# Two transformer layers with linear attention, causal attention and routed experts

A Trainium2 kernel in raw Bass, and a series of changes to it. Each change is traced through the code, then its result is given.

Sixteen sequences of 512 tokens pass through a layer with linear attention and a gated feed-forward, then a layer with rotary causal attention and an expert network over sorted tokens. `stages` builds one time-sorted list of (name, batch, index) entries, and each compute engine walks that list and runs the entries in its own `share`. Named semaphores order the engines, and `bank` and `score_banks` make PE wait for the freed count that `banks(order)` recorded before it reuses a PSUM bank. In the second attention, PE computes row-maximum scores, DVE reduces them, and the negated maxima return as two extra fp16 rows of `m.qp` that meet rows of `BIG` in `m.kp`. ACT exponentiates each score unit into a ring of four entries in `m.pt`, and `value` accumulates the weighted values and their sums in bank `m.PV`.

## The kernel

This version passes the check below. Parts that the changes do not touch are left out, as marked.

~~~python
from contextlib import ExitStack
import numpy as np
import concourse.bass as bass
from concourse import mybir
ALU = mybir.AluOpType
ACT = mybir.ActivationFunctionType
F32 = mybir.dt.float32
F16 = mybir.dt.float16
BF16 = mybir.dt.bfloat16
I32 = mybir.dt.int32
U32 = mybir.dt.uint32
AX_X = mybir.AxisListType.X
P = 128
B, L, D = 16, 512, 128
NT = L // P
H, HD = 16, 8
G = H // 4
MROW = 4 * HD
HP = H // 2
NR0, TOPK, ED = 16, 4, 64
NC = 1 + NR0 * ED // P
KVW = 2 * D + 1 + NR0
E1, F1 = 8, 512
FC = F1 // P
CAP = B * L + P
NTILE = B * NT + E1
RING = 4
SL = 5
U = 4
NTAB = NTILE + U
EPS = 1e-5
EPS_Z = 1e-4
BIG = 256.0
NSENT = 4
VW = 32
SCALE = float(np.sqrt(np.float16(D)))
K_ID, K_NEG, K_BD, K_TRI, K_ONE, K_SINB, K_COSB, K_RC, K_RS, K_SC, K_BH, K_T, K_E, K_J, K_EYE = range(15)
WIDTHS = [P, 4 * P, P, P, P, L, L, L, L, 2 * NT, H, NT, 3 * E1 + 1, NTAB, P // 2]
KO = np.concatenate([[0], np.cumsum(WIDTHS)]).astype(int)
def constants():
    f = np.float32
    t = np.zeros((P, int(KO[-1])), f)
    def put(k, v):
        t[:, KO[k]:KO[k + 1]] = v
    i = np.arange(P)
    put(K_ID, np.eye(P))
    row = i[:, None] % 64 + 64 * np.arange(2)[None, :]
    upper = np.where(i[None, None, :] > row[:, :, None], -1e10, 0.0)
    lower = np.where(i[None, None, :] < row[:, :, None], -1e10, 0.0)
    put(K_NEG, np.stack([upper, lower], 1).reshape(P, 4 * P))
    put(K_EYE, i[:, None] % 64 == np.arange(64)[None, :])
    put(K_BD, (i[:, None] // HD == i[None, :] // HD))
    put(K_BH, (i[:, None] // HD == np.arange(H)[None, :]))
    put(K_T, i[:, None] + P * np.arange(NT)[None, :])
    put(K_TRI, (i[:, None] < i[None, :]))
    put(K_ONE, 1.0)
    idx = (f(np.pi / 2) * np.arange(1, L + 1, dtype=f) / f(L)).astype(f)
    put(K_SINB, np.sin(idx).astype(f)[None, :])
    put(K_COSB, np.cos(idx).astype(f)[None, :])
    sc = np.stack([np.sin(idx).reshape(NT, P).T, np.cos(idx).reshape(NT, P).T], 1).astype(f)
    put(K_SC, sc.reshape(P, 2 * NT))
    inv = (f(1.0) / np.power(f(10000.0), np.arange(0, HD, 2, dtype=f) / f(HD))).astype(f)
    ang = (np.arange(L, dtype=f)[None, :] * inv[(i % HD) // 2][:, None]).astype(f)
    put(K_RC, np.cos(ang))
    put(K_RS, np.sin(ang) * np.where(i % 2 == 0, -1.0, 1.0)[:, None])
    put(K_E, np.concatenate([np.arange(E1) * CAP, E1 - np.arange(E1), np.arange(E1 + 1)])[None, :].astype(f))
    put(K_J, np.arange(NTAB)[None, :])
    return t
MAXIMA = [[(0, 0, 3, 0), (1, 1, 3, 0)], [(0, 2, 3, 0), (1, 3, 3, 0)],
# ... lines 70 to 72 left out
SLOTS = [[(0, 0, 0, 0), (1, 1, 0, 0)], [(0, 2, 0, 0), (1, 3, 0, 0)],
# ... lines 74 to 76 left out
NU = len(MAXIMA)
NS = SL * G
VALUES = {1: (0, 1), 3: (2, 3), 4: (4,)}
def valued(n):
    return 3 * (n // SL) + (1, 1, 2, 2, 3)[n % SL]
LEAD, VLAG = 10, 2
FIRST = [(-47, "stats0", 0), (-46, "norm0", 0), (-45.2, "xnT0", 0)]
FIRST += [(-44.6 + 0.6 * t, "kvr", t) for t in range(NT)] + [(-44.4 + 0.85 * c, "up", c) for c in range(NC)]
FIRST += [(-43.9, "q", 0), (-41.6, "kv", 0), (-42, "route0", 0), (-41, "gate", 0), (-40.3, "attn0", 0), (-39.6, "gT", 0),
          (-38.8, "at0T", 0)]
SECOND = [(-35.6, "gelu", 0)] + [(-34 + 0.9 * c, "down", c) for c in range(NC)]
SECOND += [(-25.9, "x1", 0), (-25.8, "stats1", 0), (-24.8, "norm1", 0), (-23.9, "xnT1", 0), (-22.9, "rope", 0),
           (-22.3, "parts", 0), (-22.2, "rope", 1), (-21.6, "parts", 1), (-20.6, "relay", 0), (-15.4, "v", 0),
           (-20.4, "logits", 0), (-19.8, "route1", 0), (-18.7, "expert", 0), (-17.5, "ranks", 0)]
SECOND += [(-17 + t, "sort", t) for t in range(NT)]
ATTENTION = [(u, "score", u) for u in range(NS)] + [(n - LEAD + 0.1, "max", n) for n in range(G * NU)]
ATTENTION += [((g + 1) * NU - LEAD - 0.6, "mparts", g) for g in range(G)]
ATTENTION += [((g + 1) * NU - LEAD + 0.4, "mrows", g) for g in range(G)]
ATTENTION += [(u + VLAG + 0.2, "value", u) for u in range(NS) if u % SL in VALUES]
ATTENTION += [(10 * i + 9 + VLAG + 0.3, "sums", i) for i in range(2)] + [(10 * i + 10 + VLAG, "heads", i) for i in range(2)]
ATTENTION += [(21 + VLAG, "mT", 0), (22 + VLAG, "out", 0)]
LAST = [(-19.5, "w1", 0), (-4.5, "w2", 0), (-13, "spares", 0)] + [(-12.4 + 1.2 * k, "tables", k) for k in range(6)]
LAST += [(-11, "pads", 0)] + [(-5, "load", n) for n in range(U)]
TILE0, STEP = 0, 1.3
def tile(n):
    return TILE0 + STEP * n
# ... lines 103 to 106 left out
NBETWEEN = sum(tile(n) < max(at for at, *_ in ATTENTION) + 2 * STEP for n in range(NTILE))
def stages():
    out = [(NS * b + at, name, b, i) for b in range(B) for at, name, i in FIRST + SECOND + ATTENTION]
    out += [(NS * (B - 1) + at, name, 0, i) for at, name, i in LAST]
    return [tuple(stage) for _, *stage in sorted(out, key=lambda stage: stage[0])]
FREED = {
# ... lines 113 to 116 left out
TWO = ("attn0", "rope")
# ... lines 118 to 120 left out
    def take():
        at = turns.pop(0)
        if at == held:
            turns.append(at)
            at = turns.pop(0)
        turns.append(at)
        return at
# ... lines 128 to 162 left out
    return work
def once(names):
    return names.split()
SEMS = once(
    "xnT0_mm kvr_mm up_mm q_mm kv_mm attn0_mm gT_mm at0T_mm downs y_mm xnT1_mm logits_mm qk_mm v_mm ranks_mm "
    "m_mm max_mm score_mm pv oT_mm mT_mm out_mm xsT_mm h_mm yo_mm "
    "casts xnT0 up q gT at0T e0 gelu yT xh high vst e1 mrow exp oT mT xsT staged tanh ycopy "
    "mean0 mean1 norm0 norm1 kvr ks kv px gate at0 x1 xl logits rope low onehot base slots mparts sub0 sub1 "
    "max heads x2 tables rowzero silu glu chain final "
    "fills ones var0 var1 rstd0 rstd1 qs gated rotated noaT spare nextspare rows xsorted spare_rows "
    "d_x d_w d_restx d_gate d_gates d_relayq d_relayk d_relayed d_sorted d_w1 d_w2 d_pad d_out"
) + [f"d_xs{u}" for u in range(U)] + [f"d_ys{u}" for u in range(U)] + ["d_y"]
class Memory:
    pass
def place(nc, ctx, io):
    m = Memory()
    def sb(name, shape, dt=F32, where=ctx):
        return where.enter_context(nc.sbuf_tensor(name, shape, dt))
# ... lines 181 to 187 left out
    m.kp = [sb(f"kp{i}", [P, HP, L], F16) for i in range(2)]
    flow = sb("flow", [P, 2 * NT * H * VW + RING * 2 * L])
    m.vst = [flow[:, i * NT * H * VW:(i + 1) * NT * H * VW].rearrange("p (t h c) -> p t h c", t=NT, h=H) for i in range(2)]
    m.pt = flow[:, 2 * NT * H * VW:].rearrange("p (r c) -> p r c", r=RING)
    m.yg = flow[:, :].rearrange("p (t d) -> p t d", d=D)
    m.wo1 = sb("wo1", [P, D])
    m.eyeb = sb("eyeb", [P, P // 2], BF16)
    m.identh = sb("identh", [P, P], F16)
    m.negb = sb("negb", [P, 2, 2, P], BF16)
    m.nm = sb("nm", [P, 2, NT, 4])
    m.mt = sb("mt", [P, 2, NT, 2, P], F16)
    m.nms = sb("nms", [P, NT, 2, 2])
    m.oT = sb("oT", [P, L])
    m.rsum = sb("rsum", [P, NT, 8])
    m.merged = sb("merged", [P, NT, 2, 8, HD])
# ... lines 203 to 277 left out
    m.PS = ctx.enter_context(nc.psum_tensor("PS", [P, 8, L], F32))
    m.relay = [nc.dram_tensor("relay_" + n, [H, k, HD, L], F16, kind="Internal").ap() for n, k in (("q", 2), ("k", 3))]
    m.gate_d = nc.dram_tensor("gate_rows", [NR0, L], F32, kind="Internal").ap()
    m.xs_d = nc.dram_tensor("xs", [(E1 + 1) * CAP, D + 1], F32, kind="Internal").ap()
    m.ys_d = nc.dram_tensor("ys", [B * L + (U + NTILE + 2) * P, D], F32, kind="Internal").ap()
# ... lines 283 to 286 left out
def const(m, i):
    return m.kc[:, int(KO[i]):int(KO[i + 1])]
WS = 3
NW = 13
Q = 4
def tensor_program(nc, m, s, order, work):
    pe = nc.tensor
    ident = const(m, K_ID)
    def bank(stage, n=0):
        i, freed = work[stage][n]
        if freed:
            pe.wait_ge(s[freed[0]], freed[1])
        return m.PS[:, i, :]
    def turn(ps, src, done):
        for t in range(NT):
            ins = pe.transpose(ps[:, t * P:(t + 1) * P], src(t), ident)
        ins.then_inc(s[done], 1)
    def xnT0(b, i):
        pe.wait_ge(s["norm0"], b + 1)
        turn(bank(("xnT0", b, i)), lambda t: m.xn[0][:, t, :], "xnT0_mm")
    def kvr(b, t):
        if t == 0:
            pe.wait_ge(s["xnT0"], b + 1)
        ps = bank(("kvr", b, t))
        pe.matmul(ps[:, 0:KVW], m.xnT[0][:, t * P:(t + 1) * P], m.wkv[:, :], start=True, stop=True).then_inc(s["kvr_mm"], 1)
    def up(b, c):
        ps = bank(("up", b, c))
        pe.matmul(ps, m.up[:, c * P:(c + 1) * P], m.xnT[0][:, :], start=True, stop=True).then_inc(s["up_mm"], 1)
    def q(b, i):
        ps = bank(("q", b, i))
        pe.matmul(ps, m.wq[:, :], m.xnT[0][:, :], start=True, stop=True).then_inc(s["q_mm"], 1)
    def kv(b, i):
        pe.wait_ge(s["ks"], NT * (b + 1))
        ps = bank(("kv", b, i))
        for sc in range(2):
            for t in range(NT):
                ins = pe.matmul(ps[:, sc * 256:sc * 256 + D + 1], m.ks[:, t, sc, :], m.kvr[:, t, D:2 * D + 1],
                                start=(t == 0), stop=(t == NT - 1))
        ins.then_inc(s["kv_mm"], 1)
    def attn0(b, i):
        pe.wait_ge(s["kv"], b + 1)
        pe.wait_ge(s["qs"], b + 1)
        got = [bank(("attn0", b, i), n) for n in range(2)]
        for t in range(NT):
            for sc in range(2):
                ins = pe.matmul(got[t // 2][:, t % 2 * 256:t % 2 * 256 + D + H], m.qs[:, sc, t * P:(t + 1) * P],
                                m.kvm[:, sc, :], start=(sc == 0), stop=(sc == 1))
        ins.then_inc(s["attn0_mm"], 1)
    def gT(b, i):
        pe.wait_ge(s["gate"], b + 1)
        ps = bank(("gT", b, i))
        for t in range(NT):
            ins = pe.transpose(ps[0:NR0, t * P:(t + 1) * P], m.gate[:, t, :], ident)
        ins.then_inc(s["gT_mm"], 1)
    def at0T(b, i):
        pe.wait_ge(s["at0"], b + 1)
        turn(bank(("at0T", b, i)), lambda t: m.at0[:, t, :, :].rearrange("p h d -> p (h d)"), "at0T_mm")
    def down(b, c):
        if c == 0:
            pe.wait_ge(s["at0T"], b + 1)
            pe.wait_ge(s["gelu"], b * (NC // 3) + 1)
            m.acc = bank(("down", b, c))
        else:
            pe.wait_ge(s["gated"], b * (NC - 1) + c)
        pe.matmul(m.acc, m.down[:, c, :], m.hid[:, c, :], start=(c == 0), stop=False)
        if c == NC - 1:
            pe.matmul(m.acc, m.wo[:, :], m.at0T[:, :], start=False, stop=True).then_inc(s["downs"], 1)
    def x1(b, i):
        pe.wait_ge(s["yT"], b + 1)
        turn(bank(("x1", b, i)), lambda t: m.yT[:, t * P:(t + 1) * P], "y_mm")
    def xnT1(b, i):
        pe.wait_ge(s["norm1"], b + 1)
        turn(bank(("xnT1", b, i)), lambda t: m.xn[1][:, t, 0:D], "xnT1_mm")
    def logits(b, i):
        pe.wait_ge(s["xh"], b + 1)
        ps = bank(("logits", b, i))
        for t in range(NT):
            ins = pe.matmul(ps[:, t * E1:(t + 1) * E1], m.xnT[1][:, t * P:(t + 1) * P], m.rw1[:, :], start=True, stop=True)
        ins.then_inc(s["logits_mm"], 1)
    def rope(b, n):
        pe.wait_ge(s["xl"], b + 1)
        for sw in range(2):
            ps = bank(("rope", b, n), sw)
            w = m.qk16[:, (2 * n + sw) * D:(2 * n + sw + 1) * D]
            pe.matmul(ps, w, m.xh, start=True, stop=False)
            pe.matmul(ps, w, m.xl, start=False, stop=True).then_inc(s["qk_mm"], 1)
    def v(b, i):
        ps = bank(("v", b, i))
        for t in range(NT):
            o = ps[:, t * P:(t + 1) * P]
            pe.matmul(o, m.xh[:, t * P:(t + 1) * P], m.v16[:, :], start=True, stop=False)
            ins = pe.matmul(o, m.xl[:, t * P:(t + 1) * P], m.v16[:, :], start=False, stop=True)
        ins.then_inc(s["v_mm"], 1)
# ... lines 380 to 389 left out
    def score_banks(stage):
        i, freed = work[stage][0]
        if freed:
            pe.wait_ge(s[freed[0]], freed[1])
        return m.PS[:, i:i + 2, :]
    def head(tensor, b, h, columns):
        at = 64 * (h % 2)
        return tensor[b % 2][at:at + MROW + 2, h // 2, columns]
    def masks(ps, places, side, done):
        for half in range(2):
            for k in range(2):
                first, last = places[k][0] // P, places[k][-1] // P
                o = ps[:, k, :].rearrange("p (a c) -> p a c", c=P)[:, first:last + 1:max(last - first, 1), 64 * half:64 * half + 64]
                rows = slice(64 * k, 64 * k + 64)
                ins = pe.matmul(o, m.negb[rows, side, half, :],
                                m.eyeb[rows, :].unsqueeze(1).to_broadcast([64, len(places[k]), 64]),
                                start=False, stop=(half == 1), skip_group_check=True)
        ins.then_inc(s[done], 1)
    def maxima(b, i):
        g, n = divmod(i, NU)
        if i == 0:
            pe.wait_ge(s["d_relayed"], 16 * 10 * (b + 1))
        ps = score_banks(("max", b, i))
        for k, h, qt, o in sorted(MAXIMA[n], key=lambda part: part[3]):
            w = (qt + 1) * P
            pe.matmul(ps[:, k, o:o + w], head(m.qp, b, 4 * g + h, slice(qt * P, (qt + 1) * P)),
                      head(m.kp, b, 4 * g + h, slice(0, w)), start=(o == 0), stop=False, skip_group_check=True)
        masks(ps, [[o + qt * P for bank, _, qt, o in MAXIMA[n] if bank == k] for k in range(2)], 1, "max_mm")
    def mrows(b, g):
        pe.wait_ge(s["mparts"], b * G + g + 1)
        ps = bank(("mrows", b, g)).bitcast(F16)
        for x in range(2):
            for t in range(NT):
                ins = pe.transpose(ps[:, x * L + t * P:x * L + (t + 1) * P], m.mt[:, g % 2, t, x, :], m.identh[:, :])
        ins.then_inc(s["m_mm"], 1)
    def scores(b, u):
        g = u // SL
        if u % SL == 0:
            pe.wait_ge(s["mrow"], b * G + g + 1)
        ps = score_banks(("score", b, u))
        for k, j, kt, o in sorted(SLOTS[u % SL], key=lambda part: part[3]):
            h = 4 * g + j
            pe.matmul(ps[:, k, o:o + L - kt * P], head(m.kp, b, h, slice(kt * P, (kt + 1) * P)),
                      head(m.qp, b, h, slice(kt * P, L)), start=(o == 0), stop=False, skip_group_check=True)
        masks(ps, [[o for bank, _, _, o in SLOTS[u % SL] if bank == k] for k in range(2)], 0, "score_mm")
    def value(b, u):
        g = u // SL
        pe.wait_ge(s["exp"], b * NS + u + 1)
        if u == 1:
            pe.wait_ge(s["vst"], b + 1)
        half = b * 2 + g // 2
        if u % (2 * SL) == 1 and half:
            pe.wait_ge(s["oT"], half)
        parts = [(n, *part) for n in VALUES[u % SL] for part in SLOTS[n]]
        for n, k, j, kt, o in sorted(parts, key=lambda part: part[3]):
            r = (b * NS + g * SL + n) % RING
            ins = pe.matmul(m.PS[32 * j:32 * j + 32, m.PV, kt * P:], m.vst[b % 2][:, kt, 4 * g + j, :],
                            m.pt[:, r, k * L + o:k * L + o + L - kt * P],
                            start=(g % 2 == 0 and kt == 0), stop=(kt == NT - 1), skip_group_check=True)
        ins.then_inc(s["pv"], 1)
    def heads(b, i):
        pe.wait_ge(s["oT"], 2 * b + i + 1)
        turn(bank(("heads", b, i)), lambda t: m.oT[:, t * P:(t + 1) * P], "oT_mm")
    def mT(b, i):
        pe.wait_ge(s["heads"], 2 * (b + 1))
        turn(bank(("mT", b, i)), lambda t: m.merged[:, t, :, :, :].rearrange("p a h d -> p (a h d)"), "mT_mm")
    def out(b, i):
        pe.wait_ge(s["mT"], b + 1)
        ps = bank(("out", b, i))
        for t in range(NT):
            ins = pe.matmul(ps[:, t * P:(t + 1) * P], m.mT[:, t * P:(t + 1) * P], m.wo1[:, :], start=True, stop=True)
        ins.then_inc(s["out_mm"], 1)
    def turned(_, n):
        pe.wait_ge(s[f"d_xs{n % U}"], 16 * (n // U + 1))
        ps = bank(("turned", 0, n))
        pe.transpose(ps[:, 0:P], m.xsb[:, n % U, 0:D], ident).then_inc(s["xsT_mm"], 1)
    def hidden(_, n):
        pe.wait_ge(s["staged"], n + 1)
        pe.wait_ge(s["xsT"], n + 1)
        bank(("hidden", 0, n))
        at = work[("hidden", 0, n)][0][0]
        for i in range(2 * FC):
            ins = pe.matmul(m.PS[:, at + i // FC, i % FC * P:(i % FC + 1) * P], m.w1s[:, n % WS, i * P:(i + 1) * P],
                            m.xsT[:, n % 2, :], start=True, stop=True)
        ins.then_inc(s["h_mm"], 1)
# ... lines 475 to 487 left out
    pe.wait_ge(s["d_w"], 16 * NW)
    pe.wait_ge(s["casts"], 1)
    for name, b, i in order:
        if name in share:
            share[name](b, i)
def scalar_program(nc, m, s, order, work):
    act = nc.scalar
    def wk(stage, n=0):
        return m.PS[:, work[stage][n][0], :]
    def xnT0(b, i):
        act.wait_ge(s["xnT0_mm"], b + 1)
        act.copy(m.xnT[0][:, :], wk(("xnT0", b, i))).then_inc(s["xnT0"], 1)
    def up(b, c):
        act.wait_ge(s["up_mm"], b * NC + c + 1)
        if c == 0 and b:
            act.wait_ge(s["downs"], b)
        act.copy(m.hid[:, c, :], wk(("up", b, c))).then_inc(s["up"], 1)
    def q(b, i):
        act.wait_ge(s["q_mm"], b + 1)
        if b:
            act.wait_ge(s["qs"], b)
        act.activation(m.qT[:, :], wk(("q", b, i)), ACT.Relu, bias=m.cols[:, 0:1]).then_inc(s["q"], 1)
    def route0(b, i):
        act.wait_ge(s["sub0"], b + 1)
        act.activation(m.e0[:, :, :], m.e0[:, :, :], ACT.Exp).then_inc(s["e0"], 1)
    def gT(b, i):
        act.wait_ge(s["gT_mm"], b + 1)
        if b:
            act.wait_ge(s["y_mm"], b)
        act.copy(m.gT, wk(("gT", b, i))[0:NR0, :]).then_inc(s["gT"], 1)
    def at0T(b, i):
        act.wait_ge(s["at0T_mm"], b + 1)
        act.copy(m.at0T[:, :], wk(("at0T", b, i))).then_inc(s["at0T"], 1)
    def gelu(b, i):
        act.wait_ge(s["up"], NC * (b + 1))
        for c in range(0, NC, 3):
            act.activation(m.hid[:, c:c + 3, :], m.hid[:, c:c + 3, :], ACT.Gelu).then_inc(s["gelu"], 1)
    def down(b, c):
        if c == NC - 1:
            act.wait_ge(s["downs"], b + 1)
            act.wait_ge(s["d_gate"], 16 * (b + 1))
            act.activation(m.yT[:, :], wk(("down", b, 0)), ACT.Identity, bias=m.cols[:, 1:2]).then_inc(s["yT"], 1)
    def xnT1(b, i):
        act.wait_ge(s["xnT1_mm"], b + 1)
        ps = wk(("xnT1", b, i))
        act.copy(m.xh, ps)
        act.copy(m.xnT[1][:, :], ps).then_inc(s["xh"], 1)
    def parts(b, n):
        act.wait_ge(s["rotated"], 2 * b + n + 1)
        if b:
            act.wait_ge(s["d_relay" + "qk"[n]], 16 * (2 + n) * b)
        act.copy(m.qkh[:, n, :], m.ra[:, :]).then_inc(s["high"], 1)
    def v(b, i):
        act.wait_ge(s["v_mm"], b + 1)
        if b >= 2:
            act.wait_ge(s["pv"], 3 * G * (b - 1))
        for half in range(2):
            src = wk(("v", b, i)).rearrange("p (t h d) -> p t h d", d=32, t=NT)[:, :, half::2, :]
            to = m.vst[b % 2][:, :, :, 16 * half:16 * half + HD].rearrange("p t (g j) d -> p t g j d", j=4)
            ins = act.copy(to[:, :, half::2, :, :], src.rearrange("p t g (j d) -> p t g j d", d=HD))
        ins.then_inc(s["vst"], 1)
    def route1(b, i):
        act.wait_ge(s["sub1"], b + 1)
        act.activation(m.e1[:, :, :], m.e1[:, :, :], ACT.Exp).then_inc(s["e1"], 1)
    def mrows(b, g):
        act.wait_ge(s["m_mm"], b * G + g + 1)
        ps = wk(("mrows", b, g)).bitcast(F16).rearrange("p (x l) -> p x l", x=2)
        for k in range(2):
            at = 64 * k + MROW
            ins = act.copy(m.qp[b % 2][at:at + 2, 2 * g:2 * g + 2, :], ps[at:at + 2, :, :])
        ins.then_inc(s["mrow"], 1)
    def scores(b, u):
        n = b * NS + u
        act.wait_ge(s["score_mm"], n + 1)
        if n >= RING:
            act.wait_ge(s["pv"], valued(n - RING))
        i = work[("score", b, u)][0][0]
        act.activation(m.pt[:, n % RING, :], m.PS[:, i:i + 2, :].rearrange("p k c -> p (k c)"), ACT.Exp,
                       scale=1.0 / SCALE).then_inc(s["exp"], 1)
    def sums(b, i):
        act.wait_ge(s["pv"], 3 * (b * G + 2 * i + 2))
        if b or i:
            act.wait_ge(s["oT_mm"], 2 * b + i)
        act.copy(m.oT[:, :], m.PS[:, m.PV, :]).then_inc(s["oT"], 1)
    def mT(b, i):
        act.wait_ge(s["mT_mm"], b + 1)
        act.copy(m.mT[:, :], wk(("mT", b, i))).then_inc(s["mT"], 1)
    def staged(_, n):
        if n == 0:
            act.wait_ge(s["tables"], 1)
            act.wait_ge(s["d_w1"], 16)
        off = act.value_load(m.ji[0:1, 0, n:n + 1], min_val=0, max_val=(E1 - 1) * 2 * F1)
        if n >= WS:
            act.wait_ge(s["h_mm"], n - WS + 1)
        act.copy(m.w1s[:, n % WS, :], m.w1[:, bass.ds(off, 2 * F1)]).then_inc(s["staged"], 1)
    def turned(_, n):
        act.wait_ge(s["xsT_mm"], n + 1)
        if n >= 2:
            act.wait_ge(s["h_mm"], n - 1)
        act.copy(m.xsT[:, n % 2, :], wk(("turned", 0, n))[:, 0:P]).then_inc(s["xsT"], 1)
    def hidden(_, n):
        act.wait_ge(s["h_mm"], n + 1)
        if n >= 2:
            act.wait_ge(s["silu"], n - 1)
        act.activation(m.tanh[:, n % 2, :], wk(("hidden", 0, n)), ACT.Tanh, scale=0.5).then_inc(s["tanh"], 1)
    def outputs(_, n):
        act.wait_ge(s["yo_mm"], n + 1)
        act.wait_ge(s[f"d_ys{n % U}"], 16 * (n // U + 1))
        act.copy(m.ysb[:, n % U, :], wk(("outputs", 0, n))[:, 0:D]).then_inc(s["ycopy"], 1)
    share = dict(xnT0=xnT0, up=up, q=q, route0=route0, gT=gT, at0T=at0T, gelu=gelu, down=down, xnT1=xnT1, parts=parts,
                 v=v, route1=route1, mrows=mrows, score=scores, sums=sums, mT=mT, staged=staged, turned=turned,
                 hidden=hidden, outputs=outputs)
    act.wait_ge(s["d_w"], 16 * NW)
    act.copy(m.eyeb[:, :], const(m, K_EYE))
    act.copy(m.identh[:, :], const(m, K_ID))
    act.copy(m.negb[:, :, :, :], const(m, K_NEG).rearrange("p (s h c) -> p s h c", s=2, h=2))
    act.copy(m.trib[:, :], const(m, K_TRI))
    act.copy(m.oneb[:, :], const(m, K_ONE))
    act.copy(m.wo1[:, :], m.o16[:, :]).then_inc(s["casts"], 1)
    act.wait_ge(s["fills"], 3)
    for name, b, i in order:
        if name in share:
            share[name](b, i)
def vector_program(nc, m, s, order, work):
    dve = nc.vector
    chain = [0]
    def wk(stage, n=0):
        return m.PS[:, work[stage][n][0], :]
    def alone():
        dve.sem_inc(s["junk"], 1)
    def then(ins):
        chain[0] += 1
        ins.then_inc(s["chain"], 1)
        dve.wait_ge(s["chain"], chain[0])
    def stats(n, b):
        xt = m.X[:, b * NT:(b + 1) * NT, :]
        alone()
        for t in range(NT):
            ins = dve.bn_stats(m.st[:, n, t, :], xt[:, t, :])
        then(ins)
        alone()
        for t in range(NT):
            ins = dve.bn_aggr(m.mv[:, n, t, :], m.st[:, n, t, :])
        ins.then_inc(s[f"mean{n}"], 1)
    def normalize(n, b):
        xt = m.X[:, b * NT:(b + 1) * NT, :]
        dve.wait_ge(s[f"rstd{n}"], b + 1)
        for t in range(NT):
            ins = dve.tensor_scalar(m.xn[n][:, t, 0:D], xt[:, t, :], m.mv[:, n, t, 0:1], m.rstd[:, n, t:t + 1],
                                    ALU.subtract, ALU.mult)
        ins.then_inc(s[f"norm{n}"], 1)
    def stats0(b, i):
        if b == 1:
            dve.wait_ge(s["d_restx"], 16)
        stats(0, b)
    def norm0(b, i):
        if b:
            dve.wait_ge(s["xnT0_mm"], b)
        normalize(0, b)
    def norm1(b, i):
        if b:
            dve.wait_ge(s["xnT1_mm"], b)
            dve.wait_ge(s["d_sorted"], 16 * NT * b)
        normalize(1, b)
# ... lines 652 to 670 left out
    def shifted(src, width, ex, done):
        then(dve.tensor_reduce(m.sm[:, 0, :], src, AX_X, ALU.max))
        dve.tensor_tensor(ex, src, m.sm[:, 0, :].unsqueeze(2).to_broadcast([P, NT, width]),
                          ALU.subtract).then_inc(s[done], 1)
    def shares(ex, width, out):
        then(dve.tensor_reduce(m.sm[:, 1, :], ex, AX_X, ALU.add))
        then(dve.reciprocal(m.sm[:, 2, :], m.sm[:, 1, :]))
        return dve.tensor_tensor(out, ex, m.sm[:, 2, :].unsqueeze(2).to_broadcast([P, NT, width]), ALU.mult)
    def route0(b, i):
        shifted(m.kvr[:, :, 2 * D + 1:], NR0, m.e0[:, :, :], "sub0")
# ... lines 681 to 710 left out
    def x1(b, i):
        xt = m.X[:, b * NT:(b + 1) * NT, :]
        dve.wait_ge(s["y_mm"], b + 1)
        dve.tensor_tensor(xt, xt, wk(("x1", b, i)).rearrange("p (t d) -> p t d", t=NT), ALU.add).then_inc(s["x1"], 1)
    def stats1(b, i):
        dve.wait_ge(s["x1"], b + 1)
        stats(1, b)
    def xnT1(b, i):
        dve.wait_ge(s["xh"], b + 1)
        dve.tensor_tensor(m.xl, wk(("xnT1", b, i)), m.xh, ALU.subtract).then_inc(s["xl"], 1)
    def logits(b, i):
        dve.wait_ge(s["logits_mm"], b + 1)
        dve.tensor_tensor(m.lg1[:, :, :], wk(("logits", b, i))[:, 0:NT * E1].rearrange("p (t e) -> p t e", t=NT),
                          m.rb1[:, :].unsqueeze(1).to_broadcast([P, NT, E1]), ALU.add).then_inc(s["logits"], 1)
    def rope(b, n):
        dve.wait_ge(s["qk_mm"], 2 * (2 * b + n) + 1)
        if n or b:
            dve.wait_ge(s["low"], 2 * b + n)
        dve.tensor_tensor(m.ra[:, :], wk(("rope", b, n), 0), const(m, K_RC), ALU.mult)
        dve.wait_ge(s["qk_mm"], 2 * (2 * b + n) + 2)
        dve.tensor_tensor(m.rb[:, :], wk(("rope", b, n), 1), const(m, K_RS), ALU.mult).then_inc(s["rope"], 1)
    def parts(b, n):
        dve.wait_ge(s["high"], 2 * b + n + 1)
        if b:
            dve.wait_ge(s["d_relay" + "qk"[n]], 16 * (2 + n) * b)
        dve.tensor_tensor(m.qkl[:, n, :], m.ra[:, :], m.qkh[:, n, :], ALU.subtract).then_inc(s["low"], 1)
    def route1(b, i):
        dve.wait_ge(s["logits"], b + 1)
        shifted(m.lg1[:, :, :], E1, m.e1[:, :, :], "sub1")
    def expert(b, i):
        dve.wait_ge(s["e1"], b + 1)
        then(shares(m.e1[:, :, :], E1, m.p1[:, :, :]))
        dve.tensor_reduce(m.s1[:, 3, :], m.p1[:, :, :], AX_X, ALU.max)
# ... lines 744 to 752 left out
        dve.tensor_tensor(m.ohb[:, :, :], first, desc, ALU.is_equal)
        dve.tensor_tensor(m.oh[:, :, :], first, desc, ALU.is_equal).then_inc(s["onehot"], 1)
    def ranks(b, i):
        ps = wk(("ranks", b, i))
        dve.wait_ge(s["ranks_mm"], b + 1)
        dve.wait_ge(s["onehot"], b + 1)
        then(dve.tensor_tensor(m.rk[:, :, :], ps[:, 0:NT * E1].rearrange("p (t e) -> p t e", t=NT),
                               m.base[:, :].unsqueeze(1).to_broadcast([P, NT, E1]), ALU.add))
        dve.tensor_tensor(m.base[:, :], m.base[:, :], ps[:, NT * E1:(NT + 1) * E1], ALU.add).then_inc(s["base"], 1)
        then(dve.tensor_tensor(m.rk[:, :, :], m.rk[:, :, :], m.oh[:, :, :], ALU.mult))
        dve.tensor_scalar(m.token[:, :], m.token[:, :], float(L), None, ALU.add)
# ... lines 764 to 766 left out
        dve.tensor_copy(m.xn[1][:, :, D], m.token[:, :])
        dve.tensor_copy(m.slotu[:, :], m.s1[:, 2, :]).then_inc(s["slots"], 1)
    def maxima(b, i):
        g, n = divmod(i, NU)
        bank = work[("max", b, i)][0][0]
        ps = m.PS[:, bank:bank + 2, :]
        nm = m.nm[:, g % 2, :, :]
        dve.wait_ge(s["max_mm"], b * G * NU + i + 1)
        if n < 2:
            dve.tensor_reduce(nm[:, 3, 2 * n:2 * n + 2], ps, AX_X, ALU.max, negate=True).then_inc(s["max"], 1)
        elif n < 4:
            dve.tensor_reduce(nm[:, 2, 2 * n - 4:2 * n - 2], ps[:, :, 0:3 * P], AX_X, ALU.max, negate=True)
            dve.tensor_reduce(nm[:, 0, 2 * n - 4:2 * n - 2], ps[:, :, 3 * P:], AX_X, ALU.max,
                              negate=True).then_inc(s["max"], 1)
        else:
            dve.tensor_reduce(nm[:, 1, :].rearrange("p (c k) -> p k c", k=2),
                              ps.rearrange("p k (c q) -> p k c q", c=2), AX_X, ALU.max,
                              negate=True).then_inc(s["max"], 1)
    def mparts(b, g):
        n = b * G + g
        dve.wait_ge(s["max"], (n + 1) * NU)
        if n >= 2:
            dve.wait_ge(s["m_mm"], n - 1)
        mt = m.mt[:, g % 2, :, :, :].rearrange("p t x (k r) -> p t x k r", k=2)
        nm = m.nm[:, g % 2, :, :].rearrange("p t (x k) -> p t x k", k=2)
        dve.tensor_scalar(mt[:, :, :, :, MROW], nm, 1.0 / BIG, None, ALU.mult)
        then(dve.tensor_scalar(m.nms[:, :, :, :], nm, 1.0 / BIG, None, ALU.mult))
        dve.tensor_tensor(mt[:, :, :, :, MROW + 1], m.nms[:, :, :, :], mt[:, :, :, :, MROW],
                          ALU.subtract).then_inc(s["mparts"], 1)
    def heads(b, i):
        o = wk(("heads", b, i)).rearrange("p (t h c) -> p t h c", t=NT, h=8)
        dve.wait_ge(s["oT_mm"], 2 * b + i + 1)
        if b or i:
            dve.wait_ge(s["heads"], 2 * b + i)
        then(dve.reciprocal(m.rsum[:, :, :], o[:, :, :, HD]))
        if i == 0 and b:
            dve.wait_ge(s["mT_mm"], b)
        r = m.rsum[:, :, :].unsqueeze(3).to_broadcast([P, NT, 8, HD])
        dve.tensor_tensor(m.merged[:, :, i, :, :], o[:, :, :, 0:HD], r, ALU.mult).then_inc(s["heads"], 1)
    def out(b, i):
        xt = m.X[:, b * NT:(b + 1) * NT, :]
        dve.wait_ge(s["out_mm"], b + 1)
        dve.tensor_tensor(xt, xt, wk(("out", b, i)).rearrange("p (t d) -> p t d", t=NT), ALU.add).then_inc(s["x2"], 1)
    def tables(_, k):
        E = m.kc[:, int(KO[K_E]):int(KO[K_E]) + E1]
# ... lines 812 to 814 left out
        def over_j(v):
            return v.unsqueeze(2).to_broadcast([P, E1 + 1, NTAB])
        if k == 0:
            dve.wait_ge(s["vst"], B)
            dve.wait_ge(s["d_sorted"], 16 * NT * B)
            dve.tensor_copy(ti[:, 0, 0:E1], m.base[:, :]).then_inc(s["rowzero"], 1)
            then(dve.tensor_tensor(tf[:, 0, 0:E1], m.base[:, :], E, ALU.subtract))
            then(dve.tensor_scalar(tf[:, 0, 0:E1], tf[:, 0, 0:E1], float(P - 1), None, ALU.add))
# ... lines 823 to 851 left out
    def hidden(_, n):
# ... lines 853 to 859 left out
        dve.scalar_tensor_tensor(out=m.act1[:, n % 2, :], in0=m.tanh[:, n % 2, :], scalar=0.5, in1=m.PS[:, at + 1, :],
                                 op0=ALU.mult, op1=ALU.mult).then_inc(s["glu"], 1)
    share = dict(stats0=stats0, norm0=norm0, norm1=norm1, kvr=kvr, kv=kv, route0=route0, gate=gate, attn0=attn0, x1=x1,
                 stats1=stats1, xnT1=xnT1, logits=logits, rope=rope, parts=parts, route1=route1, expert=expert,
                 ranks=ranks, max=maxima, mparts=mparts, heads=heads, out=out, tables=tables, hidden=hidden)
    dve.wait_ge(s["d_x"], 16)
    dve.wait_ge(s["fills"], 3)
    started = False
    for name, b, i in order:
# ... lines 869 to 876 left out
    for q in range(Q):
        y, xq = m.yg[:, q * n:(q + 1) * n, :], m.X[:, q * n:(q + 1) * n, :]
        dve.wait_ge(s[f"d_xs{q}"], 16 * (NTILE // U + 2))
        then(dve.tensor_tensor(y, y, m.pmax[:, q * n:(q + 1) * n].unsqueeze(2).to_broadcast([P, n, D]), ALU.mult))
        dve.tensor_tensor(xq, xq, y, ALU.add).then_inc(s["final"], 1)
def pool_program(nc, m, s, order, work):
    pool = nc.gpsimd
    def alone():
        pool.sem_inc(s["junk"], 1)
    def stats(n, b):
        pool.wait_ge(s[f"mean{n}"], b + 1)
        pool.tensor_scalar(m.ve[:, n, :], m.mv[:, n, :, 1], EPS, None, ALU.add).then_inc(s[f"var{n}"], 1)
        pool.wait_ge(s[f"var{n}"], b + 1)
        pool.tensor_tensor(m.rstd[:, n, :], m.ve[:, n, :], m.neghalf[:, :], ALU.pow).then_inc(s[f"rstd{n}"], 1)
    def stats0(b, i):
        stats(0, b)
    def stats1(b, i):
        stats(1, b)
    def q(b, i):
        pool.wait_ge(s["q"], b + 1)
        pool.tensor_tensor(m.qs[:, 0, :], m.qT[:, :], const(m, K_SINB), ALU.mult)
        pool.tensor_tensor(m.qs[:, 1, :], m.qT[:, :], const(m, K_COSB), ALU.mult).then_inc(s["qs"], 1)
    def gelu(b, i):
        pool.wait_ge(s["d_gates"], 32 * (b + 1))
        for c in range(1, NC):
            pool.wait_ge(s["gelu"], b * (NC // 3) + c // 3 + 1)
            pool.tensor_tensor(m.hid[:, c, :], m.hid[:, c, :], m.gates[:, c - 1, :], ALU.mult).then_inc(s["gated"], 1)
    def rope(b, n):
        pool.wait_ge(s["rope"], 2 * b + n + 1)
        pool.tensor_tensor(m.ra[:, :], m.ra[:, :], m.rb[:, :], ALU.add).then_inc(s["rotated"], 1)
    def sort(b, t):
        if t == 0:
            pool.wait_ge(s["slots"], b + 1)
            alone()
        pool.indirect_dma_start(m.xs_d, bass.IndirectOffsetOnAxis(ap=m.slotu[:, t:t + 1], axis=0),
                                m.xn[1][:, t, :], None).then_inc(s["d_sorted"], 16)
    def spares(_, i):
        pool.wait_ge(s["v_mm"], B)
        pool.wait_ge(s["ranks_mm"], B)
        pool.wait_ge(s["d_relayk"], 48 * B)
        pool.tensor_scalar(m.spare[:, :], const(m, K_T)[:, 0:1], float(B * L + U * P + 1), None, ALU.add).then_inc(s["spare"], 1)
        pool.tensor_scalar(m.rowu[:, :], const(m, K_T), float(B * L), None, ALU.add).then_inc(s["spare_rows"], 1)
        pool.wait_ge(s["spare_rows"], 1)
        pool.wait_ge(s["spare"], 1)
        alone()
        for u in range(U):
            pool.indirect_dma_start(m.ys_d, bass.IndirectOffsetOnAxis(ap=m.rowu[:, u:u + 1], axis=0),
                                    m.zeros[:, 0:D], None).then_inc(s[f"d_ys{u}"], 16)
    def rows(_, n):
        u = n % U
        pool.wait_ge(s[f"d_xs{u}"], 16 * (n // U + 1))
        pool.wait_ge(s[f"d_ys{u}"], 16 * (n // U + 1))
        if n:
            pool.wait_ge(s["nextspare"], n)
        pool.tensor_scalar(m.isno[:, :], m.xsb[:, u, D:D + 1], 0.0, m.spare[:, 0:1], ALU.is_lt,
                           ALU.mult).then_inc(s["spare"], 1)
        pool.wait_ge(s["spare"], n + 2)
        pool.tensor_scalar(m.rowu[:, u:u + 1], m.isno[:, :], m.xsb[:, u, D:D + 1], None, ALU.add).then_inc(s["rows"], 1)
        pool.tensor_scalar(m.spare[:, :], m.spare[:, :], float(P), None, ALU.add).then_inc(s["nextspare"], 1)
    def outputs(_, n):
        u = n % U
        pool.wait_ge(s["ycopy"], n + 1)
        pool.wait_ge(s["rows"], n + 1)
        alone()
        pool.indirect_dma_start(m.ys_d, bass.IndirectOffsetOnAxis(ap=m.rowu[:, u:u + 1], axis=0),
                                m.ysb[:, u, :], None).then_inc(s[f"d_ys{u}"], 16)
    share = dict(stats0=stats0, stats1=stats1, q=q, gelu=gelu, rope=rope, sort=sort, spares=spares, rows=rows,
                 outputs=outputs)
    pool.memset(m.neghalf[:, :], -0.5)
    pool.memset(m.zeros[:, 0:D], 0.0)
    pool.memset(m.zeros[:, D:], -1.0)
    pool.memset(m.px[:, :, NR0:], -1.0)
    pool.memset(m.mt[:, :, :, :, :], 0.0)
    for i in range(2):
        pool.memset(m.vst[i][:, :, :, :], 0.0).then_inc(s["fills"], 1)
    pool.wait_ge(s["fills"], 2)
    for i in range(2):
        for half in range(2):
            ones = m.vst[i][:, :, :, 16 * half + HD:16 * half + HD + 1].rearrange("p t (g j) d -> p t g j d", j=4)
            for t in range(NT):
                ins = pool.memset(ones[:, t, half::2, :, :], 1.0)
    ins.then_inc(s["fills"], 1)
    pool.wait_ge(s["fills"], 3)
    for i in range(2):
        for k in range(2):
            pool.memset(m.kp[i][64 * k + MROW:64 * k + MROW + 2, :, :], BIG).then_inc(s["ones"], 1)
            pool.wait_ge(s["ones"], 2 * i + k + 1)
    pool.wait_ge(s["d_w"], 16 * NW)
    for name, b, i in order:
        if name in share:
            share[name](b, i)
def sync_program(nc, m, s, io, order):
    sp = nc.sync
    def gT(b, i):
        sp.wait_ge(s["gT"], b + 1)
        if b:
            sp.wait_ge(s["d_gates"], 32 * b)
        sp.dma_start(m.gate_d, m.gT).then_inc(s["d_gate"], 16)
        sp.wait_ge(s["d_gate"], 16 * (b + 1))
        sp.wait_ge(s["attn0_mm"], b + 1)
        sp.wait_ge(s["gate"], b + 1)
        for i in range(2):
            src = m.gate_d.rearrange("(c i) l -> i c l", i=2)[i].unsqueeze(0).to_broadcast([ED, NC - 1, L])
            sp.dma_start(m.gates[i * ED:(i + 1) * ED, :, :], src).then_inc(s["d_gates"], 16)
    def parts(b, n):
        sp.wait_ge(s["low"], 2 * b + n + 1)
        if b:
            sp.wait_ge(s["d_relayed"], 16 * 10 * b)
        for c, src in enumerate((m.qkh, m.qkl, m.qkh)[:2 + n]):
            sp.dma_start(m.relay[n][:, c, :, :], src[:, n, :]).then_inc(s["d_relay" + "qk"[n]], 16)
# ... lines 987 to 1004 left out
    def w1(_, i):
        sp.wait_ge(s["downs"], B)
        sp.wait_ge(s["gated"], (NC - 1) * B)
        sp.dma_start(m.w1, io["w1"]).then_inc(s["d_w1"], 16)
    def w2(_, i):
        sp.wait_ge(s["v_mm"], B)
        sp.wait_ge(s["vst"], B)
        sp.wait_ge(s["ranks_mm"], B)
        sp.wait_ge(s["slots"], B)
        sp.wait_ge(s["d_sorted"], 16 * NT * B)
        sp.dma_start(m.w2[:, :], io["w2"]).then_inc(s["d_w2"], 16)
    def pads(_, i):
        sp.wait_ge(s["rowzero"], 1)
        for e in range(E1):
            row = sp.value_load(m.ti[0:1, 0, e:e + 1], min_val=0, max_val=E1 * CAP - P)
            sp.dma_start(m.xs_d[bass.ds(row, P), :], m.zeros[:, :]).then_inc(s["d_pad"], 16)
        sp.dma_start(m.xs_d[E1 * CAP:E1 * CAP + P, :], m.zeros[:, :]).then_inc(s["d_pad"], 16)
# ... lines 1022 to 1053 left out
def program(nc, io):
    order = stages()
    work = banks(order)
    with ExitStack() as ctx:
        s = {n: ctx.enter_context(nc.semaphore("s_" + n)) for n in SEMS + ["junk"]}
# ... lines 1059 to 1064 left out
_INS = [("x", (B, L, D), "float32"), ("consts", (P, int(KO[-1])), "float32"), ("wkv", (P, KVW), "float32"),
# ... lines 1066 to 1070 left out
def build(nc):
    io = {n: nc.dram_tensor("in_" + n, list(s), mybir.dt.from_np(np.dtype(d)), kind="ExternalInput").ap()
          for n, s, d in _INS}
    io["out"] = nc.dram_tensor("out_y", [B, L, D], F32, kind="ExternalOutput").ap()
    program(nc, io)
# ... lines 1076 to 1095 left out
def kernel(**inputs):
    import concourse.bacc as _bacc
    from concourse.bass_utils import run_bass_kernel_spmd as _run
    nc = _bacc.Bacc("TRN2", target_bir_lowering=False, num_devices=1)
    build(nc)
    arrays = {"in_" + n: np.ascontiguousarray(v) for n, v in layouts({n: np.asarray(v) for n, v in inputs.items()}).items()}
    r = _run(nc, [arrays], core_ids=[0])
    return r.results[0]["out_y"]
~~~

## The check

Each version is built for the chip and then run in the instruction-level simulator with its race detector on. The run must end, and the outputs must be finite and agree with the reference within bounds. A version can fail by a data race (a PSUM bank conflict among them), a semaphore race, a deadlock, NaN or inf, wrong values, a read of memory that it has not written, or a refusal by the build. The simulator fills memory that was never written with NaN and refuses most reads of bytes that still belong to an earlier tile.

## Change 1, to the kernel above

This one passes the check and is taken as given; a later change starts from it.

~~~diff
--- before.py
+++ after.py
@@ -85,6 +85,7 @@
 FIRST += [(-43.9, "q", 0), (-41.6, "kv", 0), (-42, "route0", 0), (-41, "gate", 0), (-40.3, "attn0", 0), (-39.6, "gT", 0),
           (-38.8, "at0T", 0)]
 SECOND = [(-35.6, "gelu", 0)] + [(-34 + 0.9 * c, "down", c) for c in range(NC)]
+SECOND += [(-34.8 + 0.9 * c, "gated", c) for c in range(1, NC)]
 SECOND += [(-25.9, "x1", 0), (-25.8, "stats1", 0), (-24.8, "norm1", 0), (-23.9, "xnT1", 0), (-22.9, "rope", 0),
            (-22.3, "parts", 0), (-22.2, "rope", 1), (-21.6, "parts", 1), (-20.6, "relay", 0), (-15.4, "v", 0),
            (-20.4, "logits", 0), (-19.8, "route1", 0), (-18.7, "expert", 0), (-17.5, "ranks", 0)]
@@ -169,7 +170,7 @@
     "casts xnT0 up q gT at0T e0 gelu yT xh high vst e1 mrow exp oT mT xsT staged tanh ycopy "
     "mean0 mean1 norm0 norm1 kvr ks kv px gate at0 x1 xl logits rope low onehot base slots mparts sub0 sub1 "
     "max heads x2 tables rowzero silu glu chain final "
-    "fills ones var0 var1 rstd0 rstd1 qs gated rotated noaT spare nextspare rows xsorted spare_rows "
+    "fills kept ones var0 var1 rstd0 rstd1 qs gated rotated noaT spare nextspare rows xsorted spare_rows "
     "d_x d_w d_restx d_gate d_gates d_relayq d_relayk d_relayed d_sorted d_w1 d_w2 d_pad d_out"
 ) + [f"d_xs{u}" for u in range(U)] + [f"d_ys{u}" for u in range(U)] + ["d_y"]
 class Memory:
@@ -429,12 +430,12 @@
         ps = score_banks(("score", b, u))
         for k, j, kt, o in sorted(SLOTS[u % SL], key=lambda part: part[3]):
             h = 4 * g + j
-            pe.matmul(ps[:, k, o:o + L - kt * P], head(m.kp, b, h, slice(kt * P, (kt + 1) * P)),
-                      head(m.qp, b, h, slice(kt * P, L)), start=(o == 0), stop=False, skip_group_check=True)
-        masks(ps, [[o for bank, _, _, o in SLOTS[u % SL] if bank == k] for k in range(2)], 0, "score_mm")
+            ins = pe.matmul(ps[:, k, o:o + L - kt * P], head(m.kp, b, h, slice(kt * P, (kt + 1) * P)),
+                            head(m.qp, b, h, slice(kt * P, L)), start=(o == 0), stop=True, skip_group_check=True)
+        ins.then_inc(s["score_mm"], 1)
     def value(b, u):
         g = u // SL
-        pe.wait_ge(s["exp"], b * NS + u + 1)
+        pe.wait_ge(s["kept"], b * NS + u + 1)
         if u == 1:
             pe.wait_ge(s["vst"], b + 1)
         half = b * 2 + g // 2
@@ -896,11 +897,23 @@
         pool.wait_ge(s["q"], b + 1)
         pool.tensor_tensor(m.qs[:, 0, :], m.qT[:, :], const(m, K_SINB), ALU.mult)
         pool.tensor_tensor(m.qs[:, 1, :], m.qT[:, :], const(m, K_COSB), ALU.mult).then_inc(s["qs"], 1)
-    def gelu(b, i):
-        pool.wait_ge(s["d_gates"], 32 * (b + 1))
-        for c in range(1, NC):
-            pool.wait_ge(s["gelu"], b * (NC // 3) + c // 3 + 1)
-            pool.tensor_tensor(m.hid[:, c, :], m.hid[:, c, :], m.gates[:, c - 1, :], ALU.mult).then_inc(s["gated"], 1)
+    def gated(b, c):
+        if c == 1:
+            pool.wait_ge(s["d_gates"], 32 * (b + 1))
+        pool.wait_ge(s["gelu"], b * (NC // 3) + c // 3 + 1)
+        pool.tensor_tensor(m.hid[:, c, :], m.hid[:, c, :], m.gates[:, c - 1, :], ALU.mult).then_inc(s["gated"], 1)
+    def scores(b, u):
+        n = b * NS + u
+        pool.wait_ge(s["exp"], n + 1)
+        at = [o for bank, _, _, o in SLOTS[u % SL] if bank == 0]
+        tiles = m.pt[:, n % RING, :].rearrange("p (t c) -> p t c", c=P)
+        if at[-1] == 3 * P:
+            diagonal = [tiles[:, o // P::NT, :] for o in at]
+        else:
+            diagonal = [tiles[:, ::NT // len(at), :]]
+        for part in diagonal:
+            ins = pool.affine_select(part, part, [[0, part.shape[1]], [1, P]], ALU.is_ge, nothing, base=0, channel_multiplier=-1)
+        ins.then_inc(s["kept"], 1)
     def rope(b, n):
         pool.wait_ge(s["rope"], 2 * b + n + 1)
         pool.tensor_tensor(m.ra[:, :], m.ra[:, :], m.rb[:, :], ALU.add).then_inc(s["rotated"], 1)
@@ -940,8 +953,9 @@
         alone()
         pool.indirect_dma_start(m.ys_d, bass.IndirectOffsetOnAxis(ap=m.rowu[:, u:u + 1], axis=0),
                                 m.ysb[:, u, :], None).then_inc(s[f"d_ys{u}"], 16)
-    share = dict(stats0=stats0, stats1=stats1, q=q, gelu=gelu, rope=rope, sort=sort, spares=spares, rows=rows,
+    share = dict(stats0=stats0, stats1=stats1, q=q, gated=gated, score=scores, rope=rope, sort=sort, spares=spares, rows=rows,
                  outputs=outputs)
+    nothing = pool.to_reg(0.0)
     pool.memset(m.neghalf[:, :], -0.5)
     pool.memset(m.zeros[:, 0:D], 0.0)
     pool.memset(m.zeros[:, D:], -1.0)
~~~

## Change 2, on top of change 1

~~~diff
--- before.py
+++ after.py
@@ -34,8 +34,8 @@
 NSENT = 4
 VW = 32
 SCALE = float(np.sqrt(np.float16(D)))
-K_ID, K_NEG, K_BD, K_TRI, K_ONE, K_SINB, K_COSB, K_RC, K_RS, K_SC, K_BH, K_T, K_E, K_J, K_EYE = range(15)
-WIDTHS = [P, 4 * P, P, P, P, L, L, L, L, 2 * NT, H, NT, 3 * E1 + 1, NTAB, P // 2]
+K_ID, K_NEG, K_BD, K_TRI, K_ONE, K_SINB, K_COSB, K_RC, K_RS, K_SC, K_BH, K_T, K_E, K_J = range(14)
+WIDTHS = [P, 4 * P, P, P, P, L, L, L, L, 2 * NT, H, NT, 3 * E1 + 1, NTAB]
 KO = np.concatenate([[0], np.cumsum(WIDTHS)]).astype(int)
 def constants():
     f = np.float32
@@ -44,11 +44,7 @@
         t[:, KO[k]:KO[k + 1]] = v
     i = np.arange(P)
     put(K_ID, np.eye(P))
-    row = i[:, None] % 64 + 64 * np.arange(2)[None, :]
-    upper = np.where(i[None, None, :] > row[:, :, None], -1e10, 0.0)
-    lower = np.where(i[None, None, :] < row[:, :, None], -1e10, 0.0)
-    put(K_NEG, np.stack([upper, lower], 1).reshape(P, 4 * P))
-    put(K_EYE, i[:, None] % 64 == np.arange(64)[None, :])
+    put(K_NEG, np.where(np.arange(L)[None, :] - (L - P) > i[:, None], -1e10, 0.0))
     put(K_BD, (i[:, None] // HD == i[None, :] // HD))
     put(K_BH, (i[:, None] // HD == np.arange(H)[None, :]))
     put(K_T, i[:, None] + P * np.arange(NT)[None, :])
@@ -192,9 +188,8 @@
     m.pt = flow[:, 2 * NT * H * VW:].rearrange("p (r c) -> p r c", r=RING)
     m.yg = flow[:, :].rearrange("p (t d) -> p t d", d=D)
     m.wo1 = sb("wo1", [P, D])
-    m.eyeb = sb("eyeb", [P, P // 2], BF16)
     m.identh = sb("identh", [P, P], F16)
-    m.negb = sb("negb", [P, 2, 2, P], BF16)
+    m.masked = sb("masked", [P, L], BF16)
     m.nm = sb("nm", [P, 2, NT, 4])
     m.mt = sb("mt", [P, 2, NT, 2, P], F16)
     m.nms = sb("nms", [P, NT, 2, 2])
@@ -396,16 +391,6 @@
     def head(tensor, b, h, columns):
         at = 64 * (h % 2)
         return tensor[b % 2][at:at + MROW + 2, h // 2, columns]
-    def masks(ps, places, side, done):
-        for half in range(2):
-            for k in range(2):
-                first, last = places[k][0] // P, places[k][-1] // P
-                o = ps[:, k, :].rearrange("p (a c) -> p a c", c=P)[:, first:last + 1:max(last - first, 1), 64 * half:64 * half + 64]
-                rows = slice(64 * k, 64 * k + 64)
-                ins = pe.matmul(o, m.negb[rows, side, half, :],
-                                m.eyeb[rows, :].unsqueeze(1).to_broadcast([64, len(places[k]), 64]),
-                                start=False, stop=(half == 1), skip_group_check=True)
-        ins.then_inc(s[done], 1)
     def maxima(b, i):
         g, n = divmod(i, NU)
         if i == 0:
@@ -413,9 +398,9 @@
         ps = score_banks(("max", b, i))
         for k, h, qt, o in sorted(MAXIMA[n], key=lambda part: part[3]):
             w = (qt + 1) * P
-            pe.matmul(ps[:, k, o:o + w], head(m.qp, b, 4 * g + h, slice(qt * P, (qt + 1) * P)),
-                      head(m.kp, b, 4 * g + h, slice(0, w)), start=(o == 0), stop=False, skip_group_check=True)
-        masks(ps, [[o + qt * P for bank, _, qt, o in MAXIMA[n] if bank == k] for k in range(2)], 1, "max_mm")
+            ins = pe.matmul(ps[:, k, o:o + w], head(m.qp, b, 4 * g + h, slice(qt * P, (qt + 1) * P)),
+                            head(m.kp, b, 4 * g + h, slice(0, w)), start=(o == 0), stop=True, skip_group_check=True)
+        ins.then_inc(s["max_mm"], 1)
     def mrows(b, g):
         pe.wait_ge(s["mparts"], b * G + g + 1)
         ps = bank(("mrows", b, g)).bitcast(F16)
@@ -599,9 +584,7 @@
                  v=v, route1=route1, mrows=mrows, score=scores, sums=sums, mT=mT, staged=staged, turned=turned,
                  hidden=hidden, outputs=outputs)
     act.wait_ge(s["d_w"], 16 * NW)
-    act.copy(m.eyeb[:, :], const(m, K_EYE))
     act.copy(m.identh[:, :], const(m, K_ID))
-    act.copy(m.negb[:, :, :, :], const(m, K_NEG).rearrange("p (s h c) -> p s h c", s=2, h=2))
     act.copy(m.trib[:, :], const(m, K_TRI))
     act.copy(m.oneb[:, :], const(m, K_ONE))
     act.copy(m.wo1[:, :], m.o16[:, :]).then_inc(s["casts"], 1)
@@ -771,18 +754,13 @@
         g, n = divmod(i, NU)
         bank = work[("max", b, i)][0][0]
         ps = m.PS[:, bank:bank + 2, :]
-        nm = m.nm[:, g % 2, :, :]
         dve.wait_ge(s["max_mm"], b * G * NU + i + 1)
-        if n < 2:
-            dve.tensor_reduce(nm[:, 3, 2 * n:2 * n + 2], ps, AX_X, ALU.max, negate=True).then_inc(s["max"], 1)
-        elif n < 4:
-            dve.tensor_reduce(nm[:, 2, 2 * n - 4:2 * n - 2], ps[:, :, 0:3 * P], AX_X, ALU.max, negate=True)
-            dve.tensor_reduce(nm[:, 0, 2 * n - 4:2 * n - 2], ps[:, :, 3 * P:], AX_X, ALU.max,
-                              negate=True).then_inc(s["max"], 1)
-        else:
-            dve.tensor_reduce(nm[:, 1, :].rearrange("p (c k) -> p k c", k=2),
-                              ps.rearrange("p k (c q) -> p k c q", c=2), AX_X, ALU.max,
-                              negate=True).then_inc(s["max"], 1)
+        alone()
+        for k, h, qt, o in MAXIMA[n]:
+            w = (qt + 1) * P
+            ins = dve.tensor_tensor_reduce(ps[:, k, o:o + w], ps[:, k, o:o + w], const(m, K_NEG)[:, L - w:], 1.0, -3e38,
+                                           ALU.add, ALU.max, m.nm[:, g % 2, qt, h:h + 1])
+        ins.then_inc(s["max"], 1)
     def mparts(b, g):
         n = b * G + g
         dve.wait_ge(s["max"], (n + 1) * NU)
@@ -790,8 +768,8 @@
             dve.wait_ge(s["m_mm"], n - 1)
         mt = m.mt[:, g % 2, :, :, :].rearrange("p t x (k r) -> p t x k r", k=2)
         nm = m.nm[:, g % 2, :, :].rearrange("p t (x k) -> p t x k", k=2)
-        dve.tensor_scalar(mt[:, :, :, :, MROW], nm, 1.0 / BIG, None, ALU.mult)
-        then(dve.tensor_scalar(m.nms[:, :, :, :], nm, 1.0 / BIG, None, ALU.mult))
+        dve.tensor_scalar(mt[:, :, :, :, MROW], nm, -1.0 / BIG, None, ALU.mult)
+        then(dve.tensor_scalar(m.nms[:, :, :, :], nm, -1.0 / BIG, None, ALU.mult))
         dve.tensor_tensor(mt[:, :, :, :, MROW + 1], m.nms[:, :, :, :], mt[:, :, :, :, MROW],
                           ALU.subtract).then_inc(s["mparts"], 1)
     def heads(b, i):
~~~

The change removes the mask matmuls from `maxima` and has the vector engine add a slice of `K_NEG` and take each row maximum with `tensor_tensor_reduce`, written in place to PSUM, with the sign moved to `mparts`. Two things are to be checked: whether `const(m, K_NEG)[:, L - w:]` masks exactly the later keys, and whether `max` orders all writes to `ps` and `m.nm` before their next users.

`K_NEG` holds -1e10 where column j of row i has j - 384 > i. With `w = (qt + 1) * P`, column c of the slice is j = 512 - w + c, so the test reads c - 128·qt > i: key c is later than query 128·qt + i. The slice is w wide, like the score part. `m.nm` now holds the maximum itself instead of its negative, and both `tensor_scalar` calls multiply by `-1.0 / BIG`. The mask and the sign are exact.

DVE waits on `max_mm` before it touches `ps`. Each instruction writes the columns it reads and one column (`qt`, `h`) of `m.nm`; the removed reductions show the parts of a bank as 512, 384 + 128 or 256 + 256, all disjoint. Only `in0` lies in PSUM, within the limit of one such input in the Trainium skill's PSUM page.

`max` rises once per unit, on the last instruction of a strict FIFO queue. A wait counted in units therefore covers the writes to `ps`, and `mparts` at `(n + 1) * NU` covers all five units. Its `then` wait ends both reads of `m.nm` before group n + 2 rewrites that half.

Verdict: it passes the check.

Result: the version passed the check.

## Change 3, on top of change 2

~~~diff
--- before.py
+++ after.py
@@ -758,7 +758,7 @@
         alone()
         for k, h, qt, o in MAXIMA[n]:
             w = (qt + 1) * P
-            ins = dve.tensor_tensor_reduce(ps[:, k, o:o + w], ps[:, k, o:o + w], const(m, K_NEG)[:, L - w:], 1.0, -3e38,
+            ins = dve.tensor_tensor_reduce(m.masked[:, 0:w], ps[:, k, o:o + w], const(m, K_NEG)[:, L - w:], 1.0, -3e38,
                                            ALU.add, ALU.max, m.nm[:, g % 2, qt, h:h + 1])
         ins.then_inc(s["max"], 1)
     def mparts(b, g):
~~~

The change sends the elementwise output of `tensor_tensor_reduce` in `maxima` to the bf16 SBUF buffer `m.masked` instead of back to `ps`. Two things are to be checked: whether successive writes to `m.masked[:, 0:w]` are ordered as the race detector requires, and whether the maximum stored in `m.nm` is as accurate as `mparts` and the later exponential need.

`MAXIMA[0]` holds the parts `(0, 0, 3, 0)` and `(1, 1, 3, 0)`, so `qt` is 3 and `w` is 512 for both. Both instructions write `m.masked[:, 0:512]`, the whole of the single [128, 512] buffer. The stage's wait on `max_mm` and the call to `alone()` come before the loop. `ins.then_inc(s["max"], 1)` comes after it and sits on the second instruction only. Between the two writes DVE waits on nothing that the first one raises. Queue order is not such a wait: the Trainium skill's VectorE page says the flush between two instructions is no data-visibility fence. The second write to `m.masked` is unordered against the first, already in unit 0 of batch 0.

`m.nm` is F32 and receives the reduction, which the engine computes in fp32; bf16 is the type of the elementwise output. The two maxima go to separate columns, (3, 0) and (3, 1), and a shift of the maximum would cancel when `heads` divides by the sum of the same exponentials. Accuracy holds. The values do not depend on the order of the two writes, since `mparts` reads `m.nm` and no printed line reads `m.masked`, but the race detector refuses the overlapping writes.

Verdict: it fails with a data race.

Result: the version failed with a data race.

~~~text
RaceCondition: Single-core race (core 0)
WRITE(masked) without proper synchronization with prior op WRITE(masked) which is DVE instruction #139, but this WRITE is only synchronized with DVE instructions through #138.
Prior Instruction I-4617 : DVE TENSOR_TENSOR_REDUCE_ADD_MAX out=[dt.bfloat16@masked_set:[[512, 128], [1, 512]], dt.float32@nm_set+12:[[32, 128], [1, 1]]] in=[dt.float32@PS_set:[[4096, 128], [1, 512]], dt.float32@kc_set+128:[[3201, 128], [1, 512]], -300000000000000000000000000000000000000, 1] isa_opcode=174 verify=True op_name=TENSOR_TENSOR_REDUCE_ADD_MAX rd1_en=True subdim=0 shape=CustomDveShape.TTSS imm2=0.0 row=1 perf_max=0 stateful=False 
[cut]
~~~

## Change 4, on top of change 2

~~~diff
--- before.py
+++ after.py
@@ -77,20 +77,24 @@
     return 3 * (n // SL) + (1, 1, 2, 2, 3)[n % SL]
 LEAD, VLAG = 10, 2
 FIRST = [(-47, "stats0", 0), (-46, "norm0", 0), (-45.2, "xnT0", 0)]
-FIRST += [(-44.6 + 0.6 * t, "kvr", t) for t in range(NT)] + [(-44.4 + 0.85 * c, "up", c) for c in range(NC)]
+FIRST += [(-44.6 + 0.6 * t, "kvr", t) for t in range(NT)] + [(-36.5 + 0.3 * c, "up", c) for c in range(NC)]
 FIRST += [(-43.9, "q", 0), (-41.6, "kv", 0), (-42, "route0", 0), (-41, "gate", 0), (-40.3, "attn0", 0), (-39.6, "gT", 0),
           (-38.8, "at0T", 0)]
-SECOND = [(-35.6, "gelu", 0)] + [(-34 + 0.9 * c, "down", c) for c in range(NC)]
-SECOND += [(-34.8 + 0.9 * c, "gated", c) for c in range(1, NC)]
+SECOND = [(-33.9 + 0.9 * c, "down", c) for c in range(NC)]
+SECOND += [(-36 + 0.36 * c, "gated", c) for c in range(1, NC)]
 SECOND += [(-25.9, "x1", 0), (-25.8, "stats1", 0), (-24.8, "norm1", 0), (-23.9, "xnT1", 0), (-22.9, "rope", 0),
            (-22.3, "parts", 0), (-22.2, "rope", 1), (-21.6, "parts", 1), (-20.6, "relay", 0), (-15.4, "v", 0),
            (-20.4, "logits", 0), (-19.8, "route1", 0), (-18.7, "expert", 0), (-17.5, "ranks", 0)]
 SECOND += [(-17 + t, "sort", t) for t in range(NT)]
-ATTENTION = [(u, "score", u) for u in range(NS)] + [(n - LEAD + 0.1, "max", n) for n in range(G * NU)]
-ATTENTION += [((g + 1) * NU - LEAD - 0.6, "mparts", g) for g in range(G)]
-ATTENTION += [((g + 1) * NU - LEAD + 0.4, "mrows", g) for g in range(G)]
-ATTENTION += [(u + VLAG + 0.2, "value", u) for u in range(NS) if u % SL in VALUES]
-ATTENTION += [(10 * i + 9 + VLAG + 0.3, "sums", i) for i in range(2)] + [(10 * i + 10 + VLAG, "heads", i) for i in range(2)]
+def score(u):
+    return 0.87 * u + (2.6 if u >= 4 else 0)
+def maximum(n):
+    return 1.45 * n - LEAD + 0.1 if n < 9 else 3.6 + 0.35 * (n - 9) if n < 17 else 7.2 + 1.2 * (n - 17)
+ATTENTION = [(score(u), "score", u) for u in range(NS)] + [(maximum(n), "max", n) for n in range(G * NU)]
+ATTENTION += [(maximum((g + 1) * NU - 1) + 0.4, "mparts", g) for g in range(G)]
+ATTENTION += [(max(maximum((g + 1) * NU - 1) + 1.2, 6.15 if g else -9) if 2 < maximum((g + 1) * NU - 1) < 7 else maximum((g + 1) * NU - 1) + 1.2, "mrows", g) for g in range(G)]
+ATTENTION += [(score(u) + VLAG + 0.2, "value", u) for u in range(NS) if u % SL in VALUES]
+ATTENTION += [(score(10 * i + 9) + VLAG + 0.3, "sums", i) for i in range(2)] + [(score(10 * i + 9) + 0.9 + VLAG, "heads", i) for i in range(2)]
 ATTENTION += [(21 + VLAG, "mT", 0), (22 + VLAG, "out", 0)]
 LAST = [(-19.5, "w1", 0), (-4.5, "w2", 0), (-13, "spares", 0)] + [(-12.4 + 1.2 * k, "tables", k) for k in range(6)]
 LAST += [(-11, "pads", 0)] + [(-5, "load", n) for n in range(U)]
@@ -163,7 +167,7 @@
 SEMS = once(
     "xnT0_mm kvr_mm up_mm q_mm kv_mm attn0_mm gT_mm at0T_mm downs y_mm xnT1_mm logits_mm qk_mm v_mm ranks_mm "
     "m_mm max_mm score_mm pv oT_mm mT_mm out_mm xsT_mm h_mm yo_mm "
-    "casts xnT0 up q gT at0T e0 gelu yT xh high vst e1 mrow exp oT mT xsT staged tanh ycopy "
+    "casts xnT0 up q gT at0T e0 yT xh high vst e1 mrow exp oT mT xsT staged tanh ycopy "
     "mean0 mean1 norm0 norm1 kvr ks kv px gate at0 x1 xl logits rope low onehot base slots mparts sub0 sub1 "
     "max heads x2 tables rowzero silu glu chain final "
     "fills kept ones var0 var1 rstd0 rstd1 qs gated rotated noaT spare nextspare rows xsorted spare_rows "
@@ -189,7 +193,6 @@
     m.yg = flow[:, :].rearrange("p (t d) -> p t d", d=D)
     m.wo1 = sb("wo1", [P, D])
     m.identh = sb("identh", [P, P], F16)
-    m.masked = sb("masked", [P, L], BF16)
     m.nm = sb("nm", [P, 2, NT, 4])
     m.mt = sb("mt", [P, 2, NT, 2, P], F16)
     m.nms = sb("nms", [P, NT, 2, 2])
@@ -340,7 +343,7 @@
     def down(b, c):
         if c == 0:
             pe.wait_ge(s["at0T"], b + 1)
-            pe.wait_ge(s["gelu"], b * (NC // 3) + 1)
+            pe.wait_ge(s["up"], b * NC + 1)
             m.acc = bank(("down", b, c))
         else:
             pe.wait_ge(s["gated"], b * (NC - 1) + c)
@@ -580,7 +583,7 @@
         act.wait_ge(s["yo_mm"], n + 1)
         act.wait_ge(s[f"d_ys{n % U}"], 16 * (n // U + 1))
         act.copy(m.ysb[:, n % U, :], wk(("outputs", 0, n))[:, 0:D]).then_inc(s["ycopy"], 1)
-    share = dict(xnT0=xnT0, up=up, q=q, route0=route0, gT=gT, at0T=at0T, gelu=gelu, down=down, xnT1=xnT1, parts=parts,
+    share = dict(xnT0=xnT0, up=up, q=q, route0=route0, gT=gT, at0T=at0T, down=down, xnT1=xnT1, parts=parts,
                  v=v, route1=route1, mrows=mrows, score=scores, sums=sums, mT=mT, staged=staged, turned=turned,
                  hidden=hidden, outputs=outputs)
     act.wait_ge(s["d_w"], 16 * NW)
@@ -878,7 +881,7 @@
     def gated(b, c):
         if c == 1:
             pool.wait_ge(s["d_gates"], 32 * (b + 1))
-        pool.wait_ge(s["gelu"], b * (NC // 3) + c // 3 + 1)
+        pool.wait_ge(s["up"], b * NC + c + 1)
         pool.tensor_tensor(m.hid[:, c, :], m.hid[:, c, :], m.gates[:, c - 1, :], ALU.mult).then_inc(s["gated"], 1)
     def scores(b, u):
         n = b * NS + u
~~~

The change takes the `gelu` stage and semaphore out of the schedule, makes `down` and `gated` wait on `up`, deletes `m.masked`, and re-times the up-projection, score, maximum and value stages. Two things are to be checked: whether the new order lets every wait on `mrow`, `pv` and the freed banks be met, and whether `m.hid` holds the Gelu of the up-projection when `gated` and `down` read it.

All engines walk one sorted list, so a wait is met when its producer stands earlier. The `mrows` entries fall at -2.9, 6.15, 6.55 and 10.8, before scores 0, 5, 10 and 15 at 0, 6.95, 11.3 and 15.65. The ring wait of unit n needs a `value` entry no later than score(n - 3) + 2.2, and score n comes at least 2.61 after score n - 3. `program` computes `banks(order)` from the new list, and score, max and up banks are read under the entry that fills them. The order lets these waits be met.

ACT's `up` still executes `act.copy(m.hid[:, c, :], wk(("up", b, c)))` and raises `up`. The activation with `ACT.Gelu` sits in the function `gelu`, whose entry has left `SECOND` and whose name has left ACT's `share`, so its body is not executed. `gated` c waits for `b * NC + c + 1` and multiplies the raw projection by the gates; `down` 0 takes raw chunk 0 after `b * NC + 1`. The semaphores are satisfied by linear values. `m.acc`, `m.yT` and the residual added in `x1` then come from a feed-forward without its nonlinearity, in every batch, and the output is far from the reference.

Verdict: it gives wrong values.

Result: the version gave wrong values.

~~~text
output 0 (16, 512, 128): relative error 5.436e-01 (under 2e-2 is asked for); farthest at (14, 40, 26): 17.130603790283203 for -9.767711639404297
~~~
